# A change to a kernel

A Trainium2 kernel in raw Bass. Each change is traced through the code before it is run; then its result is given, and at the end why.

## The inputs

From the reference program:

~~~python
kernel_name = 'mk_audio_tower_d1_tok_audfeat768_r4_4eade9'
~~~

The reference program's inputs, by name, type and shape:

~~~text
x: float32 [128, 125, 192]
L0_tok_gamma: float32 [192]
L0_tok_beta: float32 [192]
L0_tok_w: float32 [192]
L0_tok_b: float32 [1]
L0_attn_w_qkv: float32 [192, 2304]
L0_attn_w_out: float32 [768, 192]
L0_attn_b_out: float32 [192]
L0_ffn_shared_gate: float32 [192, 384]
L0_ffn_shared_up: float32 [192, 384]
L0_ffn_shared_down: float32 [384, 192]
L0_ffn_routed_gate: float32 [3, 192, 384]
L0_ffn_routed_up: float32 [3, 192, 384]
L0_ffn_routed_down: float32 [3, 384, 192]
L0_ffn_router_w: float32 [192, 3]
L0_ffn_routing_bias: float32 [3]
~~~

## The kernel

This version passes the check below. Parts that the changes do not touch are left out, as marked.

~~~python
from contextlib import ExitStack
import concourse.bass as bass
from concourse import mybir
ALU = mybir.AluOpType
# ... lines 5 to 11 stand in the diff
DH = 64
TOPK = 2
class Group:
    def __init__(self, reg, off=0):
        self.reg, self.off = reg, off
    def __add__(self, n):
        return Group(self.reg, self.off + n)
    def count(self, per, k):
        fixed = self.off * per + k
        return fixed if self.reg is None else self.reg * per + fixed
    def index(self):
        return self.count(1, 0)
def wait(eng, sem, g, per, k):
    v = g.count(per, k)
    if not isinstance(v, int) or v > 0:
        eng.wait_ge(sem, v)
def wait_apart(eng, sem, g, per, k, passed):
    wait(eng, sem, g, per, k)
    eng.sem_inc(passed, 1)
def audio_tower_kernel(nc, x, gamma, beta, tok_w, tok_b, w_qkv, w_out, b_out, sh_gate, sh_up, sh_down,
                       rt_gate, rt_up, rt_down, router_w, routing_bias, out):
    B, N, D = x.shape
    KEEP = int(N * 0.7)
    GB = 4
    NG = B // GB
    TOK = GB * KEEP
    NT = 3
    TT = TOK // NT
    D1 = 128
    D2 = D - D1
    INNER = HEADS * DH
    E = rt_gate.shape[0]
    NE = E + 1
    I = sh_gate.shape[1]
    IC = I // 128
    HC = NE * IC
    QK = 2 * INNER // 128
    OC = INNER // 128
    HU = 4
    UNITS = GB * HEADS // HU
# ... lines 52 to 62 stand in the diff
             if b * KEEP < (t + 1) * TT and (b + 1) * KEEP > t * TT]
    NP = len(PAIRS)
    with ExitStack() as ctx:
        def sb(name, shape, dt=F32):
            return ctx.enter_context(nc.sbuf_tensor(name, shape, dt))
        def sem(name):
            return ctx.enter_context(nc.semaphore(name))
        w_hi = sb("w_hi", [128, 2, WC], F32R)
        w_lo = sb("w_lo", [128, 2, WC], F32R)
        w_down = sb("w_down", [128, NE, IC, D])
        w_o = sb("w_o", [128, OC, D])
        w_router = sb("w_router", [128, E, D])
        ident = sb("ident", [128, 128])
# ... lines 76 to 83 stand in the diff
        neg_half = sb("neg_half", [128, GB])
        eps = sb("eps", [128, GB])
        xt = sb("xt", [N, GB, D])
        xc = sb("xc", [N, GB, D])
        bst = sb("bst", [N, GB, 6])
        mv = sb("mv", [N, GB, 2])
        rstd = sb("rstd", [N, GB])
        neg_mean = sb("neg_mean", [N, GB])
# ... lines 92 to 98 stand in the diff
        acc = sb("acc", [TT, NT, D])
        xn = sb("xn", [TT, NT, D])
        xs = sb("xs", [TT, NT, 3 * 128], F32R)
# ... lines 102 to 104 left out
        xT = sb("xT", [128, 3, TOK], F32R)
        yT = sb("yT", [128, 3, TOK], F32R)
        qk = sb("qk", [128, QK, TOK])
        oT = qk[:, 0:OC, :]
        v1 = sb("v1", [KEEP, GB, HEADS, VW])
        def pairs_of(u):
            return [divmod(HU * (u // 2) + i, PH) for i in range(HU)]
        p = sb("p", [KEEP, 2, HU, KEEP])
# ... lines 113 to 123 stand in the diff
        pr = sb("pr", [TT, NT, E])
        cmp = sb("cmp", [TT, NT, 6])
        keep = sb("keep", [TT, NT, E])
        den = sb("den", [TT, NT, 2])
        rden = sb("rden", [TT, NT])
        cw = sb("cw", [TT, NT, E])
        ps = ctx.enter_context(nc.psum_tensor("ps", [128, 8, 512], F32))
        GU0 = 4
# ... lines 132 to 138 stand in the diff
            s_pe smax ssub sexp t_pe pte pv_pe orec onm ot_pe oev_a oev_d wo_pe h2s
            yt_pe yev_a yev_d gate_pe up_pe tanhs silus hts dn_pe comb
            passed_d passed_p
            rdot rz rexp rone rprob rcmp rkeep rden_s cws""".split()
        S = {n: sem("s_" + n) for n in names}
        def bank(k, parts, cols):
            return ps[0:parts, k, 0:cols]
        DVE_OUT = [n for n in range(NPR) if n % 4 == 3]
        ACT_OUT = [n for n in range(NPR) if n % 4 != 3]
        def copied(eng, g, n):
            d, a = sum(m <= n for m in DVE_OUT), sum(m <= n for m in ACT_OUT)
            wait(eng, S["prj_a"], g, len(ACT_OUT), a)
            wait(eng, S["prj_d"], g, len(DVE_OUT), d)
        TERMS = [("lo", 0, 0), ("hi", 0, 2), ("lo", 1, 1), ("hi", 1, 1), ("hi", 0, 0)]
        half = {"hi": w_hi, "lo": w_lo}
        CS = 4 * NT
        block = ctx.enter_context(nc.Block())
# ... lines 156 to 162 stand in the diff
                sp.dma_start(xt[:, :, :], src.rearrange("b n d -> n b d")).then_inc(S["ld_x"], 16)
            def load_piece(k):
                if k >= 2:
                    if k - 2 < NPQ:
                        sp.wait_ge(S["w_los_d"], k - 1)
# ... lines 168 to 174 stand in the diff
                    parts = [(gt, 0, I), (up, I, 2 * I)]
                for w, a, b in parts:
                    sp.dma_start(stage[:, k % 2, 0, a:b], w[0:D1, :]).then_inc(S[f"ld_w{k % 2}"], 16)
                    sp.dma_start(stage[0:D2, k % 2, 1, a:b], w[D1:D, :]).then_inc(S[f"ld_w{k % 2}"], 16)
                    sp.dma_start(stage[D2:2 * D2, k % 2, 1, a:b], w[D1:D, :]).then_inc(S[f"ld_w{k % 2}"], 16)
            def store(g):
                sp.wait_ge(S["comb"], g.count(CS, CS))
                v = g.index()
                flat = out.rearrange("b k d -> (b k) d")
# ... lines 184 to 197 stand in the diff
                load_piece(k)
            sp.dma_start(w_o[:, :, :], w_out.rearrange("(c p) d -> p c d", p=128)).then_inc(S["ld_small"], 16)
            sp.dma_start(w_down[:, 0, :, :], sh_down.rearrange("(c p) d -> p c d", p=128)).then_inc(S["ld_small"], 16)
# ... lines 201 to 216 stand in the diff
            step(Group(None, NG - 2), True, True, False)
            step(Group(None, NG - 1), True, False, False)
            store(Group(None, NG - 1))
            sp.wait_ge(S["st_out"], 16 * NG)
        @block.tensor
        def _(pe):
            mm = nc.tensor.matmul
            def rank_rows(g):
                wait(pe, S["f_score"], g, 1, 1)
                wait(pe, S["xev_d"], g + -1, 1, 1)
                for b in range(GB):
# ... lines 228 to 247 stand in the diff
                        last = mm(ps[:, banks[k], t * TT:(t + 1) * TT], xs[:, t, 128 * k:128 * (k + 1)].bitcast(F32),
                                  ident[0:TT, 0:TT], start=True, stop=True, is_transpose=True)
                    last.then_inc(done, 1)
# ... lines 251 to 257 stand in the diff
                wait(pe, S["xev_d"], g, 1, 1)
                for n in range(NPR):
                    bk = GU0 + n % 4
                    if n < 4:
                        wait(pe, S["comb"], g + -2, CS, CS)
                    else:
                        m = n - 4
                        if m in DVE_OUT:
# ... lines 266 to 297 stand in the diff
                    wait(pe, S["ssub"], g, UNITS, u - 1)
                r = DH * (u % 2)
                for i, (b, c) in enumerate(pairs_of(u)):
                    last = mm(ps[0:KEEP, u % 2, i * KEEP:(i + 1) * KEEP], qk[r:r + DH, c, KEEP * b:KEEP * (b + 1)],
                              qk[r:r + DH, QK // 2 + c, KEEP * b:KEEP * (b + 1)], start=True, stop=True)
                last.then_inc(S["s_pe"], 1)
            def transpose_p(g, u):
                wait(pe, S["sexp"], g, UNITS, u + 1)
                if u > 0:
                    wait(pe, S["pte"], g, UNITS, u)
                for k in range(HU):
                    last = mm(ps[0:KEEP, 2, k * KEEP:(k + 1) * KEEP], p[:, u % 2, k, :], ident[0:KEEP, 0:KEEP],
                              start=True, stop=True, is_transpose=True)
                last.then_inc(S["t_pe"], 1)
# ... lines 312 to 320 stand in the diff
                    last = mm(ps[0:KEEP, 3, i * VW:(i + 1) * VW], pT[:, u % 2, i, :], v1[:, b, 2 * c + u % 2, :],
                              start=True, stop=True)
                last.then_inc(S["pv_pe"], 1)
            def gate_up(g, c, projected):
                if c == 0:
                    wait(pe, S["yev_a"], g, 2, 2)
                    wait(pe, S["yev_d"], g, 1, 1)
                    if g.reg is None and g.off == 0:
                        pe.wait_ge(S["w_his"], NPW)
# ... lines 330 to 337 left out
                for up in range(2):
                    dst = bank(GU0 + 2 * (c % 2) + up, 128, TOK)
                    c0 = 3 * INNER + e * 2 * I + up * I + 128 * ic
                    for k, (hl, wc, xk) in enumerate(TERMS):
                        last = mm(dst, half[hl][:, wc, c0:c0 + 128], yT[:, xk, :], start=(k == 0), stop=(k == 4))
                    last.then_inc(S["up_pe" if up else "gate_pe"], 1)
            def down(g, n):
                t, pair = divmod(n, 2)
                if n == 0:
                    wait(pe, S["hts"], g, HC, HC)
                    if g.reg is None and g.off == 0:
                        pe.wait_ge(S["ld_small"], 16 * (1 + NE))
                if n >= 4:
                    wait(pe, S["comb"], g, CS, 2 * (n - 3))
                for e in range(2):
                    for c in range(IC):
                        ex = 2 * pair + e
                        last = mm(ps[0:TT, GU0 + n % 4, D * e:D * (e + 1)], hT[:, ex * IC + c, TT * t:TT * (t + 1)],
                                  w_down[:, ex, c, :], start=(c == 0), stop=(c == IC - 1))
                last.then_inc(S["dn_pe"], 1)
            def out_to_features(g, c):
# ... lines 359 to 363 left out
                for b in range(GB):
                    last = mm(ps[:, c % 2, KEEP * b:KEEP * (b + 1)], o[:, b * PH + c, :],
                              ident[0:KEEP, 0:KEEP], start=True, stop=True, is_transpose=True)
                last.then_inc(S["ot_pe"], 1)
            def project_out(g, nxt):
# ... lines 369 to 374 left out
                for t in range(NT):
                    dst = ps[0:TT, 1, t * D:(t + 1) * D] if t < NT - 1 else ps[0:TT, 2, 0:D]
                    for c in range(OC):
                        last = mm(dst, oT[:, c, TT * t:TT * (t + 1)], w_o[:, c, :], start=(c == 0), stop=(c == OC - 1))
                    if t >= NT - 2:
                        last.then_inc(S["wo_pe"], 1)
# ... lines 381 to 383 left out
                to_features((2, 0, 1), S["yt_pe"])
            def step(g, ffn, nxt, nxt2, attn=True):
# ... lines 386 to 410 stand in the diff
                    project_out(g, nxt)
                if nxt:
                    project(g + 1, g + 2 if nxt2 else None, g)
                elif attn:
                    experts_to_features(g)
# ... lines 416 to 422 stand in the diff
            with pe.Fori(1, NG - 2) as i:
                step(Group(i), True, True, True)
            step(Group(None, NG - 2), True, True, False)
            step(Group(None, NG - 1), True, False, False)
            step(Group(None, NG), True, False, False, attn=False)
        @block.scalar
        def _(act):
            af = nc.scalar.activation
# ... lines 431 to 443 stand in the diff
                af(xs[:, :, 0:D], xn[:, :, :], ACT.Copy).then_inc(S["x_hi"], 1)
            def high_part_experts(g, nxt):
                wait(act, S["y_norm"], g, 1, 1)
                if nxt:
                    wait(act, S["xt_pe"], g + 1, 3, 3)
                af(xs[:, :, 0:D], xn[:, :, :], ACT.Copy).then_inc(S["y_hi"], 1)
            def centre(g):
                wait(act, S["f_negmu"], g, 1, 1)
                wait(act, S["f_dot"], g, GB, 0)
                for b in range(GB):
                    af(xc[:, b, :], xt[:, b, :], ACT.Identity, bias=neg_mean[:, b:b + 1]).then_inc(S["f_xc"], 1)
            def features(dst, k, bk, src, g, done):
                wait(act, src, g, 3, k + 1)
# ... lines 457 to 468 stand in the diff
                af(v, v, ACT.Exp, scale=SCALE).then_inc(S["sexp"], 1)
            def copy_pT(g, u):
                wait(act, S["t_pe"], g, UNITS, u + 1)
                if u >= 2:
                    wait(act, S["pv_pe"], g, UNITS, u - 1)
                af(pT[:, u % 2, :, :], bank(2, KEEP, HU * KEEP).rearrange("q (a n) -> q a n", a=HU),
                   ACT.Copy).then_inc(S["pte"], 1)
# ... lines 476 to 480 left out
            def out_features(g, c):
                wait(act, S["ot_pe"], g, OC, c + 1)
                af(oT[:, c, :], bank(c % 2, 128, TOK), ACT.Copy).then_inc(S["oev_a"], 1)
            def router_exp(g):
                wait(act, S["rz"], g, 1, 1)
                af(ez[:, :, :], z[:, :, :], ACT.Exp, scale=-1.0).then_inc(S["rexp"], 1)
            def step(g, ffn, nxt, nxt2, attn=True):
                for s in range(UNITS + 1):
                    if ffn and s >= 1:
                        tanh_gate(g + -1, s - 1)
                    if attn and s < UNITS:
# ... lines 492 to 499 stand in the diff
                if nxt:
# ... lines 501 to 523 stand in the diff
            first = Group(None)
            split_weights(0)
# ... lines 526 to 540 stand in the diff
            step(Group(None, NG - 2), True, True, False)
            step(Group(None, NG - 1), True, False, False)
            step(Group(None, NG), True, False, False, attn=False)
        @block.vector
        def _(dve):
# ... lines 546 to 553 stand in the diff
                    v.bn_stats(bst[:, b, :], xt[:, b, :]).then_inc(S["f_bn"], 1)
                wait(dve, S["f_bn"], g, GB, GB)
                wait_apart(dve, S["f_eps"], g, 1, 0, S["passed_d"])
# ... lines 557 to 571 left out
            def rank(g, b):
# ... lines 573 to 578 left out
                wait(dve, S["f_rank"], g, 2 * GB, 2 * b)
                v.scalar_tensor_tensor(out=junk[:, 1, :], in0=row, scalar=s, in1=earlier[:, :], op0=ALU.is_equal,
                                       op1=ALU.mult, accum_out=rk[:, 1, b:b + 1]).then_inc(S["f_rank"], 1)
            def masks(g):
                wait(dve, S["f_rank"], g, 2 * GB, 2 * GB)
                v.tensor_tensor(rk[:, 2, :], rk[:, 0, :], rk[:, 1, :], ALU.add).then_inc(S["f_rk"], 1)
                wait(dve, S["f_rk"], g, 3, 1)
                v.tensor_scalar(rk[:, 3, :], rk[:, 2, :], float(KEEP), 4096.0, ALU.is_ge, ALU.mult).then_inc(S["f_rk"], 1)
# ... lines 587 to 598 stand in the diff
                wait_apart(dve, S[k + "_bn"], g, NT, NT, S["passed_d"])
                for t in range(NT):
                    v.bn_aggr(lmv[:, t, :], lst[:, t, :]).then_inc(S[k + "_aggr"], 1)
            def normalise(src, g, k, other, split):
# ... lines 603 to 605 left out
                for t in range(NT):
                    last = v.tensor_scalar(xn[:, t, :], src[:, t, :], lmv[:, t, 0:1], lrs[:, t:t + 1],
                                           ALU.subtract, ALU.mult)
                last.then_inc(S[k + "_norm"], 1)
            def features(dst, bk, src, g, done):
                wait(dve, src, g, 3, 2)
# ... lines 612 to 623 stand in the diff
                                AX_X, ALU.max).then_inc(S["smax"], 1)
            def shift_scores(g, u):
                wait(dve, S["smax"], g, UNITS, u + 1)
                if u >= 2:
                    wait(dve, S["t_pe"], g, UNITS, u - 1)
                v.tensor_tensor(p[:, u % 2, :, :], bank(u % 2, KEEP, HU * KEEP).rearrange("q (a m) -> q a m", a=HU),
                                mx[:, u % 2, :].unsqueeze(2).to_broadcast([KEEP, HU, KEEP]),
                                ALU.subtract).then_inc(S["ssub"], 1)
            def row_sums(g, u):
                wait(dve, S["pv_pe"], g, UNITS, u + 1)
                s = bank(3, KEEP, HU * VW).rearrange("q (a d) -> q a d", a=HU)
                v.reciprocal(rsum[:, u % 2, :], s[:, :, DH]).then_inc(S["orec"], 1)
            def normalise_out(g, u):
# ... lines 637 to 643 stand in the diff
                                ALU.mult).then_inc(S["onm"], 1)
            def gated(g, c):
# ... lines 646 to 655 left out
            def out_features(g, c):
                wait(dve, S["ot_pe"], g, OC, c + 1)
                v.tensor_copy(oT[:, c, :], bank(c % 2, 128, TOK)).then_inc(S["oev_d"], 1)
            def combine(g, n):
                t, pair = divmod(n, 2)
                if n == 0:
                    wait(dve, S["cws"], g, 1, 1)
                    wait(dve, S["st_out"], g, 16, 0)
                wait(dve, S["dn_pe"], g, 2 * NT, n + 1)
                bk = ps[0:TT, GU0 + n % 4, :]
                a = acc[:, t, :]
                def mine(k):
                    wait(dve, S["comb"], g, CS, 4 * t + k)
                if pair == 0:
                    v.tensor_tensor(a, bk[:, 0:D], h2[:, t, :], ALU.add).then_inc(S["comb"], 1)
                    mine(1)
                    v.scalar_tensor_tensor(out=a, in0=bk[:, D:2 * D], scalar=cw[:, t, 0:1], in1=a, op0=ALU.mult,
                                           op1=ALU.add).then_inc(S["comb"], 1)
                else:
                    mine(2)
                    v.scalar_tensor_tensor(out=a, in0=bk[:, 0:D], scalar=cw[:, t, 1:2], in1=a, op0=ALU.mult,
                                           op1=ALU.add).then_inc(S["comb"], 1)
                    mine(3)
                    v.scalar_tensor_tensor(out=a, in0=bk[:, D:2 * D], scalar=cw[:, t, 2:3], in1=a, op0=ALU.mult,
                                           op1=ALU.add).then_inc(S["comb"], 1)
# ... lines 681 to 709 left out
            def step(g, ffn, nxt, nxt2, attn=True):
                for s in range(UNITS + 1):
# ... lines 712 to 724 left out
                    if attn and s < UNITS:
                        row_max(g, s)
                    if ffn and s >= 2:
# ... lines 728 to 733 stand in the diff
                    gated(g + -1, HC - 1)
                if attn:
                    normalise_out(g, UNITS - 2)
                if ffn:
                    hidden(g + -1, HC - 1)
                if attn:
                    row_sums(g, UNITS - 1)
                    normalise_out(g, UNITS - 1)
# ... lines 742 to 748 stand in the diff
                if ffn:
                    combine(g + -1, 1)
                if nxt:
                    normalise(h, g + 1, "x", "y", g + -1)
                if ffn:
                    combine(g + -1, 2)
                if attn:
# ... lines 756 to 771 stand in the diff
                    residual(g)
                    ln_stats(h2, g, "y")
                if nxt:
# ... lines 775 to 793 left out
                if nxt:
                    projected(g + 1, 15)
                if attn:
# ... lines 797 to 804 stand in the diff
                                   op1=ALU.add, accum_out=score0[:, 0:1]).then_inc(S["c_bw"], 1)
            dve.wait_ge(S["c_bw"], 1)
            v.tensor_tensor(score0[:, 0:1], score0[:, 0:1], score0[:, 1:2], ALU.add).then_inc(S["c_s0"], 1)
            first = Group(None)
            dve.wait_ge(S["ld_bias"], 48)
# ... lines 810 to 814 left out
            dve.wait_ge(S["c_s0"], 1)
            score_stats(first)
# ... lines 817 to 829 stand in the diff
            features(xT, 3, S["xt_pe"], first, S["xev_d"])
            score_dots(first + 1)
            for n in DVE_OUT:
# ... lines 833 to 844 left out
        def _(pool):
# ... lines 846 to 851 left out
            q.affine_select(out=ident[:, :], in_=ident[:, :], compare_op=ALU.not_equal, fill=1.0, base=0,
                            pattern=[[-1, 128]], channel_multiplier=1).then_inc(S["c_ident"], 1)
            pool.wait_ge(S["c_mask"], 1)
            q.affine_select(out=earlier[:, :], in_=earlier[:, :], compare_op=ALU.is_gt, fill=0.0, base=0,
                            pattern=[[-1, N]], channel_multiplier=1).then_inc(S["c_mask"], 1)
# ... lines 857 to 864 stand in the diff
                wait(pool, S["f_scale"], g, 1, 0)
                q.tensor_tensor(rstd[:, :], mv[:, :, 1], eps[0:N, 0:GB], ALU.add).then_inc(S["f_eps"], 1)
                wait(pool, S["f_eps"], g, 1, 1)
                q.tensor_tensor(rstd[:, :], rstd[:, :], neg_half[0:N, 0:GB], ALU.pow).then_inc(S["f_rstd"], 1)
            def ln_rstd(g, k):
                wait(pool, S[k + "_aggr"], g, NT, NT)
                q.tensor_tensor(lrs[:, :], lmv[:, :, 1], eps[0:TT, 0:NT], ALU.add).then_inc(S[k + "_eps"], 1)
                wait(pool, S[k + "_eps"], g, 1, 1)
                q.tensor_tensor(lrs[:, :], lrs[:, :], neg_half[0:TT, 0:NT], ALU.pow).then_inc(S[k + "_rstd"], 1)
            def low_part(g, k):
                wait(pool, S[k + "_hi"], g, 1, 1)
# ... lines 876 to 883 stand in the diff
            def router_pick(g):
                wait(pool, S["rprob"], g, 1, 1)
                wait(pool, S["comb"], g, CS, 0)
# ... lines 887 to 889 left out
                q.tensor_tensor(cmp[:, :, 2], p1, p2, ALU.subtract).then_inc(S["rcmp"], 1)
                wait_apart(pool, S["rcmp"], g, 4, 1, S["passed_p"])
# ... lines 892 to 903 left out
                q.tensor_tensor(den[:, :, 0], keep[:, :, 0], keep[:, :, 1], ALU.add).then_inc(S["rkeep"], 1)
                wait(pool, S["rkeep"], g, 4, 3)
                q.tensor_tensor(den[:, :, 1], den[:, :, 0], keep[:, :, 2], ALU.add).then_inc(S["rkeep"], 1)
                wait(pool, S["rden_s"], g, 1, 1)
                q.tensor_tensor(cw[:, :, :], keep[:, :, :], rden[:, :].unsqueeze(2).to_broadcast([TT, NT, E]),
# ... lines 909 to 922 stand in the diff
                    ln_rstd(g, "y")
                if nxt:
                    residual_bias(g + 1)
                if attn:
                    low_part(g, "y")
# ... lines 928 to 939 stand in the diff
            step(Group(None, NG - 2), True, True, False)
            step(Group(None, NG - 1), True, False, False)
            step(Group(None, NG), True, False, False, attn=False)
# ... lines 943 to 963 left out
~~~

## The check

Each version is built for the chip and then run in the instruction-level simulator with its race detector on. The run must end, and the outputs must be finite and agree with the reference within bounds. A version can fail by a data race, a semaphore race, a deadlock, NaN or inf, wrong values, a read of memory that it has not written, or a refusal by the build. The simulator fills memory that was never written with NaN and refuses most reads of bytes that still belong to an earlier tile. The race detector takes semaphore waits and drains, with what follows from them, as order. Queue order serves between TensorE's matmuls and transposes, except in the row-tile case below; on another engine it does not order a compute instruction's write after an earlier compute instruction's read, whatever the distance. It also counts as data races, when nothing orders them, two engines on one PSUM bank and 32-partition quadrant, reads included; two matmuls from different row tiles of one tiling mode into one bank and quadrant; and two Pool instructions in which different Q7 cores both read or both write the same 16 partitions, the cores being counted from each operand's start partition. A wait on an engine's compute instruction covers its earlier compute instructions. Most reads of SBUF or PSUM bytes last written under another tensor's name are refused, padding included.

## Change 1, to the kernel above

~~~diff
--- before.py
+++ after.py
@@ -5,7 +5,9 @@
 ACT = mybir.ActivationFunctionType
 F32 = mybir.dt.float32
 F32R = mybir.dt.float32r
+F16 = mybir.dt.float16
 I16 = mybir.dt.int16
+U32 = mybir.dt.uint32
 AX_X = mybir.AxisListType.X
 LN_EPS = 1e-5
 HEADS = 12
@@ -52,11 +54,13 @@
     PH = HEADS // 2
     VH = INNER // 2
     VW = DH + 1
-    NPR = QK + 2 * GB
+    NV = 2 * NT
+    NPR = NV + QK
     WC = 3 * INNER + NE * 2 * I
     PIECE = 768
     NPQ = 3 * INNER // PIECE
     NPW = WC // PIECE
+    PIECES = [2, 0, 1] + list(range(NPQ, NPW))
     SCALE = DH ** -0.5
     assert TOK % NT == 0 and TOK <= 512 and NE * IC == UNITS and 2 * I == PIECE and E == 3 and TOPK == 2
     PAIRS = [(b, t) for b in range(GB) for t in range(NT)
@@ -76,8 +80,7 @@
         earlier = sb("earlier", [N, N])
         place = sb("place", [N, NP, TT], I16)
         gw = sb("gw", [128, D])
-        brow = sb("brow", [128, D])
-        wrow = sb("wrow", [128, D])
+        token = sb("token", [N, GB], F16)
         bias_o = sb("bias_o", [128, D])
         bias_r = sb("bias_r", [128, E])
         score0 = sb("score0", [128, 2])
@@ -92,7 +95,9 @@
         score = sb("score", [N, 3, GB])
         junk = sb("junk", [N, 2, N])
         rk = sb("rk", [N, 4, GB])
-        mask = sb("mask", [N, NP, TT])
+        row0 = sb("row0", [TT, NT])
+        idx = sb("idx", [TT, NT], U32)
+        mask = sb("mask", [N, NP, TT], F16)
         h = sb("h", [TT, NT, D])
         hb = sb("hb", [TT, NT, D])
         h2 = sb("h2", [TT, NT, D])
@@ -113,11 +118,16 @@
         pT = sb("pT", [KEEP, 2, HU, KEEP])
         mx = sb("mx", [KEEP, 2, HU])
         rsum = sb("rsum", [KEEP, 2, HU])
-        o = sb("o", [KEEP, GB * PH, 2 * DH])
+        o_v = sb("o_v", [128, GB * PH * 2 * DH])
+        o = o_v[0:KEEP, :].rearrange("q (n d) -> q n d", d=2 * DH)
+        vt = o_v[0:TT, 0:NT * HEADS * VW].rearrange("q (t n) -> q t n", t=NT)
+        vth = o_v[0:TT, 0:NT * HEADS * VW].rearrange("q (t a d) -> q t a d", t=NT, a=HEADS)
         hT = sb("hT", [128, HC, TOK])
         th = sb("th", [128, 2, TOK])
         stage = hT[:, :, :].rearrange("p c n -> p (c n)")[:, 0:4 * PIECE].rearrange(
             "p (r a n) -> p r a n", r=2, a=2)
+        spare = hT[:, :, :].rearrange("p c n -> p (c n)")[:, 4 * PIECE:4 * PIECE + 2 * D]
+        wrow, brow = spare[:, 0:D], spare[:, D:2 * D]
         z = sb("z", [TT, NT, E])
         rjunk = sb("rjunk", [TT, E, D])
         ez = sb("ez", [TT, NT, E])
@@ -132,7 +142,7 @@
         names = """ld_const ld_bias ld_w0 ld_w1 ld_x st_out ld_small
             c_ident c_mask c_ones c_neg c_gw c_bw c_s0 c_rw w_his w_los_d w_los_p
             f_bn f_aggr f_negmu f_eps f_rstd f_xc f_dot f_scale f_score f_bc f_rank f_rk f_mask
-            sel hev hbs
+            f_sel f_row f_idx ld_h ld_v v_ones hbs
             x_bn x_aggr x_eps x_rstd x_norm x_hi x_lo
             y_bn y_aggr y_eps y_rstd y_norm y_hi y_lo
             xt_pe xev_a xev_d prj prj_a prj_d
@@ -156,7 +166,7 @@
         @block.sync
         def _(sp):
             def bcast(dst, src, done):
-                sp.dma_start(dst[:, :], src.partition_broadcast(128)).then_inc(S[done], 16)
+                sp.dma_start(dst, src.partition_broadcast(128)).then_inc(S[done], 16)
             def load_x(g):
                 v = g.index()
                 src = x[v * GB:v * GB + GB] if isinstance(v, int) else x[bass.ds(v * GB, GB), :, :]
@@ -168,7 +178,8 @@
                     else:
                         sp.wait_ge(S["w_los_p"], k - 1 - NPQ)
                 if k < NPQ:
-                    parts = [(w_qkv[:, PIECE * k:PIECE * (k + 1)], 0, PIECE)]
+                    c = PIECES[k]
+                    parts = [(w_qkv[:, PIECE * c:PIECE * (c + 1)], 0, PIECE)]
                 else:
                     e = k - NPQ
                     gt, up = (sh_gate, sh_up) if e == 0 else (rt_gate[e - 1], rt_up[e - 1])
@@ -184,14 +195,14 @@
                 dst = flat[v * TOK:(v + 1) * TOK] if isinstance(v, int) else flat[bass.ds(v * TOK, TOK), :]
                 sp.dma_start(dst.rearrange("(t q) d -> q t d", t=NT), acc[:, :, :]).then_inc(S["st_out"], 16)
             load_x(Group(None))
-            bcast(gw, gamma, "ld_const")
+            bcast(gw[:, :], gamma, "ld_const")
             bcast(wrow, tok_w, "ld_const")
             bcast(brow, beta, "ld_const")
             sp.dma_start(score0[:, 1:2], tok_b.partition_broadcast(128)).then_inc(S["ld_const"], 16)
             load_piece(0)
             load_piece(1)
-            bcast(bias_o, b_out, "ld_bias")
-            bcast(bias_r, routing_bias, "ld_bias")
+            bcast(bias_o[:, :], b_out, "ld_bias")
+            bcast(bias_r[:, :], routing_bias, "ld_bias")
             sp.dma_start(rjunk[:, :, :].rearrange("q e d -> q (e d)"),
                          router_w.rearrange("d e -> (d e)").partition_broadcast(TT)).then_inc(S["ld_bias"], 16)
             for k in range(2, NPQ):
@@ -201,16 +212,26 @@
             for e in range(E):
                 sp.dma_start(w_down[:, e + 1, :, :],
                              rt_down[e].rearrange("(c p) d -> p c d", p=128)).then_inc(S["ld_small"], 16)
-            sp.wait_ge(S["sel"], 2)
+            sp.wait_ge(S["f_dot"], GB)
             load_x(Group(None, 1))
             for k in range(NPQ, NPW):
                 load_piece(k)
+            def align_v(g):
+                wait(sp, S["v_ones"], g, 1, 1)
+                copied(sp, g, NV - 1)
+                for b, t in PAIRS:
+                    lo, hi = max(b * KEEP, t * TT), min((b + 1) * KEEP, (t + 1) * TT)
+                    sp.dma_start(v1[lo - b * KEEP:hi - b * KEEP, b, :, :].rearrange("q a d -> q (a d)"),
+                                 vt[lo - t * TT:hi - t * TT, t, :]).then_inc(S["ld_v"], 16)
             def step(g, ffn, nxt, nxt2):
                 if nxt2:
-                    wait(sp, S["sel"], g + 1, 2, 2)
+                    wait(sp, S["f_dot"], g + 1, GB, GB)
                     load_x(g + 2)
                 if ffn:
                     store(g + -1)
+                if nxt:
+                    align_v(g + 1)
+            align_v(Group(None))
             step(Group(None), False, True, True)
             with sp.Fori(1, NG - 2) as i:
                 step(Group(i), True, True, True)
@@ -228,20 +249,14 @@
                     last = mm(ps[0:N, 3, b * N:(b + 1) * N], score[:, 2, b:b + 1].to_broadcast([N, N]),
                               ident[0:N, 0:N], start=True, stop=True, is_transpose=True)
                 last.then_inc(S["f_bc"], 1)
-            def select(g, tiles):
-                if 0 in tiles:
-                    wait(pe, S["f_mask"], g, GB, GB)
-                    wait(pe, S["ld_x"], g, 16, 16)
-                    wait(pe, S["pte"], g, UNITS, 0)
-                for t in tiles:
-                    if t == NT - 1:
-                        wait(pe, S["onm"], g, UNITS, 0)
+            def select(g):
+                wait(pe, S["f_mask"], g, GB, GB)
+                for t in range(NT):
                     mine = [n for n, (b, u) in enumerate(PAIRS) if u == t]
-                    dst = ps[0:TT, 2, t * D:(t + 1) * D] if t < NT - 1 else ps[0:TT, 3, 0:D]
                     for n in mine:
-                        last = mm(dst, mask[:, n, :], xt[:, PAIRS[n][0], :], start=(n == mine[0]), stop=(n == mine[-1]))
-                    if t >= NT - 2:
-                        last.then_inc(S["sel"], 1)
+                        last = mm(ps[0:TT, 3, 4 * t:4 * t + 1], mask[:, n, :], token[:, PAIRS[n][0]:PAIRS[n][0] + 1],
+                                  start=(n == mine[0]), stop=(n == mine[-1]))
+                last.then_inc(S["f_sel"], 1)
             def to_features(banks, done):
                 for k in range(3):
                     for t in range(NT):
@@ -251,7 +266,10 @@
             def tokens_to_features(g):
                 wait(pe, S["x_hi"], g, 1, 1)
                 wait(pe, S["x_lo"], g, 1, 1)
+                wait(pe, S["pte"], g, UNITS, 0)
+                wait(pe, S["onm"], g, UNITS, 0)
                 wait(pe, S["oev_a"], g, OC // 2, 0)
+                wait(pe, S["f_idx"], g, 1, 1)
                 to_features((2, 3, 0), S["xt_pe"])
             def project(g, rows, experts):
                 wait(pe, S["xev_a"], g, 2, 2)
@@ -266,32 +284,32 @@
                             wait(pe, S["prj_d"], g, len(DVE_OUT), DVE_OUT.index(m) + 1)
                         else:
                             wait(pe, S["prj_a"], g, len(ACT_OUT), ACT_OUT.index(m) + 1)
-                    if g.reg is None and g.off == 0:
-                        k = min(n * 128 // PIECE, NPQ - 1)
-                        if n in (0, PIECE // 128, QK):
-                            pe.wait_ge(S["w_his"], k + 1)
-                            pe.wait_ge(S["w_los_d"], k + 1)
-                    if n < QK:
+                    if g.reg is None and g.off == 0 and (n == 0 or n >= NV and (n - NV) % (PIECE // 128) == 0):
+                        k = 1 if n == 0 else 2 + (n - NV) // (PIECE // 128)
+                        pe.wait_ge(S["w_his"], k)
+                        pe.wait_ge(S["w_los_d"], k)
+                    if n >= NV:
+                        c = n - NV
                         dst = bank(bk, 128, TOK)
                     else:
-                        b, f = divmod(n - QK, 2)
-                        dst = bank(bk, KEEP, VH)
+                        t, f = divmod(n, 2)
+                        dst = bank(bk, TT, VH)
                     for k, (hl, wc, xk) in enumerate(TERMS):
                         w = half[hl]
-                        if n < QK:
-                            last = mm(dst, w[:, wc, 128 * n:128 * (n + 1)], xT[:, xk, :], start=(k == 0), stop=(k == 4))
+                        if n >= NV:
+                            last = mm(dst, w[:, wc, 128 * c:128 * (c + 1)], xT[:, xk, :], start=(k == 0), stop=(k == 4))
                         else:
                             c0 = 2 * INNER + VH * f
-                            last = mm(dst, xT[:, xk, KEEP * b:KEEP * (b + 1)], w[:, wc, c0:c0 + VH],
+                            last = mm(dst, xT[:, xk, TT * t:TT * (t + 1)], w[:, wc, c0:c0 + VH],
                                       start=(k == 0), stop=(k == 4))
                     last.then_inc(S["prj"], 1)
-                    if n == 6 and rows is not None:
+                    if n == 5 and rows is not None:
                         rank_rows(rows)
-                    if n == 15 and experts is not None:
+                    if n == 13 and experts is not None:
                         experts_to_features(experts)
             def scores(g, u):
                 if u == 0:
-                    copied(pe, g, QK - 1)
+                    copied(pe, g, NPR - 1)
                     wait(pe, S["yev_d"], g + -1, 1, 1)
                     wait(pe, S["yev_a"], g + -1, 2, 2)
                 if u >= 2:
@@ -312,9 +330,9 @@
             def weigh_v(g, u, ranked=False):
                 wait(pe, S["pte"], g, UNITS, u + 1)
                 if u == 0:
-                    copied(pe, g, NPR - 1)
+                    wait(pe, S["ld_v"], g, 16 * NP, 16 * NP)
                 if u == 0 and ranked:
-                    wait(pe, S["f_rank"], g + 1, 2 * GB, 2 * GB)
+                    wait(pe, S["f_idx"], g + 1, 1, 1)
                 if u > 0:
                     wait(pe, S["onm"], g, UNITS, u)
                 for i, (b, c) in enumerate(pairs_of(u)):
@@ -386,25 +404,25 @@
                 for s in range(UNITS + 1):
                     if attn and s < UNITS:
                         scores(g, s)
+                    if nxt and s == 0:
+                        select(g + 1)
                     if ffn and s >= 1:
                         gate_up(g + -1, s - 1, attn)
                     if attn and s >= 1:
                         transpose_p(g, s - 1)
                     if attn and s >= 2:
                         weigh_v(g, s - 2, nxt)
-                if nxt:
-                    select(g + 1, range(NT - 1))
+                if ffn:
+                    down(g + -1, 0)
                 if attn:
                     weigh_v(g, UNITS - 1)
                 if ffn:
-                    down(g + -1, 0)
-                if nxt:
-                    select(g + 1, [NT - 1])
+                    down(g + -1, 1)
                 for c in range(OC):
                     if attn:
                         out_to_features(g, c)
-                    if ffn and c + 1 < 2 * NT:
-                        down(g + -1, c + 1)
+                    if ffn and c + 2 < 2 * NT:
+                        down(g + -1, c + 2)
                 if nxt:
                     tokens_to_features(g + 1)
                 if attn:
@@ -416,7 +434,7 @@
             pe.wait_ge(S["c_ident"], 2)
             first = Group(None)
             rank_rows(first)
-            select(first, range(NT))
+            select(first)
             tokens_to_features(first)
             project(first, first + 1, None)
             step(first, False, True, True)
@@ -431,13 +449,8 @@
             def split_weights(k):
                 loads = sum(3 if m < NPQ else 6 for m in range(k % 2, k + 1, 2))
                 act.wait_ge(S[f"ld_w{k % 2}"], 16 * loads)
-                af(w_hi[:, :, PIECE * k:PIECE * (k + 1)], stage[:, k % 2, :, :], ACT.Copy).then_inc(S["w_his"], 1)
-            def copy_selected(g):
-                wait(act, S["sel"], g, 2, 1)
-                wait(act, S["hbs"], g, 1, 0)
-                af(h[:, 0:2, :], ps[0:TT, 2, 0:2 * D].rearrange("q (t d) -> q t d", t=2), ACT.Copy).then_inc(S["hev"], 1)
-                wait(act, S["sel"], g, 2, 2)
-                af(h[:, 2, :], ps[0:TT, 3, 0:D], ACT.Copy).then_inc(S["hev"], 1)
+                c = PIECES[k]
+                af(w_hi[:, :, PIECE * c:PIECE * (c + 1)], stage[:, k % 2, :, :], ACT.Copy).then_inc(S["w_his"], 1)
             def high_part_tokens(g):
                 wait(act, S["x_norm"], g, 1, 1)
                 wait(act, S["yt_pe"], g + -1, 3, 0)
@@ -457,12 +470,12 @@
                 af(dst[:, k, :], bank(bk, 128, TOK), ACT.Copy).then_inc(done, 1)
             def projected(g, n):
                 wait(act, S["prj"], g, NPR, n + 1)
-                if n < QK:
-                    af(qk[:, n, :], bank(GU0 + n % 4, 128, TOK), ACT.Copy).then_inc(S["prj_a"], 1)
+                if n >= NV:
+                    af(qk[:, n - NV, :], bank(GU0 + n % 4, 128, TOK), ACT.Copy).then_inc(S["prj_a"], 1)
                 else:
-                    b, f = divmod(n - QK, 2)
-                    af(v1[:, b, f * 6:f * 6 + 6, 0:DH],
-                       bank(GU0 + n % 4, KEEP, VH).rearrange("q (a d) -> q a d", d=DH), ACT.Copy).then_inc(S["prj_a"], 1)
+                    t, f = divmod(n, 2)
+                    af(vth[:, t, f * 6:f * 6 + 6, 0:DH],
+                       bank(GU0 + n % 4, TT, VH).rearrange("q (a d) -> q a d", d=DH), ACT.Copy).then_inc(S["prj_a"], 1)
             def exponentials(g, u):
                 wait(act, S["ssub"], g, UNITS, u + 1)
                 v = p[:, u % 2, :, :]
@@ -492,8 +505,8 @@
                         exponentials(g, s)
                     if attn and s >= 1:
                         copy_pT(g, s - 1)
-                if nxt:
-                    copy_selected(g + 1)
+                    if not ffn and s % 3 == 1 and s < UNITS:
+                        split_weights(NPQ + s // 3)
                 if attn:
                     out_features(g, 0)
                     out_features(g, 2)
@@ -501,23 +514,24 @@
                     high_part_tokens(g + 1)
                 if attn:
                     out_features(g, 4)
+                if nxt:
+                    features(xT, 0, 2, S["xt_pe"], g + 1, S["xev_a"])
+                    features(xT, 2, 0, S["xt_pe"], g + 1, S["xev_a"])
                 if nxt2:
                     centre(g + 2)
                 if nxt:
-                    features(xT, 0, 2, S["xt_pe"], g + 1, S["xev_a"])
-                    features(xT, 2, 0, S["xt_pe"], g + 1, S["xev_a"])
                     for n in ACT_OUT[0:5]:
                         projected(g + 1, n)
                 if attn:
                     high_part_experts(g, nxt)
                 if nxt:
-                    for n in ACT_OUT[5:12]:
+                    for n in ACT_OUT[5:11]:
                         projected(g + 1, n)
                 if attn:
                     features(yT, 0, 2, S["yt_pe"], g, S["yev_a"])
                     features(yT, 2, 1, S["yt_pe"], g, S["yev_a"])
                 if nxt:
-                    for n in ACT_OUT[12:]:
+                    for n in ACT_OUT[11:]:
                         projected(g + 1, n)
                 if attn:
                     router_exp(g)
@@ -526,15 +540,12 @@
             centre(first)
             for k in range(1, NPQ):
                 split_weights(k)
-            copy_selected(first)
             high_part_tokens(first)
             centre(first + 1)
             features(xT, 0, 2, S["xt_pe"], first, S["xev_a"])
             features(xT, 2, 0, S["xt_pe"], first, S["xev_a"])
             for n in ACT_OUT:
                 projected(first, n)
-            for k in range(NPQ, NPW):
-                split_weights(k)
             step(first, False, True, True)
             with act.Fori(1, NG - 2) as i:
                 step(Group(i), True, True, True)
@@ -546,8 +557,9 @@
             v = nc.vector
             def split_low(k):
                 dve.wait_ge(S["w_his"], k + 1)
-                v.tensor_tensor(w_lo[:, :, PIECE * k:PIECE * (k + 1)], stage[:, k % 2, :, :],
-                                w_hi[:, :, PIECE * k:PIECE * (k + 1)].bitcast(F32), ALU.subtract).then_inc(S["w_los_d"], 1)
+                c = PIECES[k]
+                v.tensor_tensor(w_lo[:, :, PIECE * c:PIECE * (c + 1)], stage[:, k % 2, :, :],
+                                w_hi[:, :, PIECE * c:PIECE * (c + 1)].bitcast(F32), ALU.subtract).then_inc(S["w_los_d"], 1)
             def score_stats(g):
                 wait(dve, S["ld_x"], g, 16, 16)
                 for b in range(GB):
@@ -587,12 +599,20 @@
                 wait(dve, S["f_rk"], g, 3, 2)
                 v.tensor_tensor(rk[:, 3, :], rk[:, 3, :], rk[:, 2, :], ALU.add).then_inc(S["f_rk"], 1)
                 wait(dve, S["f_rk"], g, 3, 3)
-                wait(dve, S["sel"], g, 2, 0)
+                wait(dve, S["f_sel"], g, 1, 0)
                 for b in range(GB):
                     mine = [n for n, (c, t) in enumerate(PAIRS) if c == b]
                     a, z_ = mine[0], mine[-1] + 1
                     v.tensor_scalar(mask[:, a:z_, :], place[:, a:z_, :], rk[:, 3, b:b + 1], None,
                                     ALU.is_equal).then_inc(S["f_mask"], 1)
+            def kept_numbers(g):
+                wait(dve, S["f_sel"], g, 1, 1)
+                wait(dve, S["f_row"], g, 1, 1)
+                wait(dve, S["ld_h"], g, 16 * NT, 0)
+                v.tensor_tensor(idx[:, :], ps[0:TT, 3, 0:4 * NT].rearrange("q (t c) -> q t c", c=4)[:, :, 0], row0[:, :],
+                                ALU.add).then_inc(S["f_idx"], 1)
+                wait(dve, S["f_idx"], g, 1, 1)
+                v.tensor_scalar(row0[:, :], row0[:, :], float(GB * N), None, ALU.add).then_inc(S["f_row"], 1)
             def ln_stats(src, g, k):
                 for t in range(NT):
                     v.bn_stats(lst[:, t, :], src[:, t, :]).then_inc(S[k + "_bn"], 1)
@@ -612,12 +632,12 @@
                 v.tensor_copy(dst[:, 1, :], bank(bk, 128, TOK)).then_inc(done, 1)
             def projected(g, n):
                 wait(dve, S["prj"], g, NPR, n + 1)
-                if n < QK:
-                    v.tensor_copy(qk[:, n, :], bank(GU0 + n % 4, 128, TOK)).then_inc(S["prj_d"], 1)
+                if n >= NV:
+                    v.tensor_copy(qk[:, n - NV, :], bank(GU0 + n % 4, 128, TOK)).then_inc(S["prj_d"], 1)
                 else:
-                    b, f = divmod(n - QK, 2)
-                    v.tensor_copy(v1[:, b, f * 6:f * 6 + 6, 0:DH],
-                                  bank(GU0 + n % 4, KEEP, VH).rearrange("q (a d) -> q a d", d=DH)).then_inc(S["prj_d"], 1)
+                    t, f = divmod(n, 2)
+                    v.tensor_copy(vth[:, t, f * 6:f * 6 + 6, 0:DH],
+                                  bank(GU0 + n % 4, TT, VH).rearrange("q (a d) -> q a d", d=DH)).then_inc(S["prj_d"], 1)
             def row_max(g, u):
                 wait(dve, S["s_pe"], g, UNITS, u + 1)
                 v.tensor_reduce(mx[:, u % 2, :], bank(u % 2, KEEP, HU * KEEP).rearrange("q (a m) -> q a m", a=HU),
@@ -637,7 +657,7 @@
                 s = bank(3, KEEP, HU * VW).rearrange("q (a d) -> q a d", a=HU)
                 wait(dve, S["orec"], g, UNITS, u + 1)
                 if u == 0:
-                    wait(dve, S["ot_pe"], g, OC, 0)
+                    wait(dve, S["ld_v"], g, 16 * NP, 16 * NP)
                 k = HU * (u // 2)
                 v.tensor_tensor(o[:, k:k + HU, DH * (u % 2):DH * (u % 2 + 1)], s[:, :, 0:DH],
                                 rsum[:, u % 2, :].unsqueeze(2).to_broadcast([KEEP, HU, DH]),
@@ -728,6 +748,8 @@
                         hidden(g + -1, s - 2)
                     if attn and s < UNITS:
                         shift_scores(g, s)
+                    if nxt and s == 0:
+                        kept_numbers(g + 1)
                 if attn:
                     row_sums(g, UNITS - 2)
                 if ffn:
@@ -742,7 +764,7 @@
                 if ffn:
                     combine(g + -1, 0)
                 if nxt:
-                    wait(dve, S["hev"], g + 1, 2, 2)
+                    wait(dve, S["ld_h"], g + 1, 16 * NT, 16 * NT)
                     ln_stats(h, g + 1, "x")
                 if attn:
                     out_features(g, 1)
@@ -756,16 +778,16 @@
                     out_features(g, 3)
                 if ffn:
                     combine(g + -1, 3)
-                if ffn:
-                    combine(g + -1, 4)
-                if attn:
-                    out_features(g, 5)
                 if nxt2:
                     score_stats(g + 2)
                 if ffn:
+                    combine(g + -1, 4)
+                if attn:
+                    out_features(g, 5)
+                if nxt:
+                    features(xT, 3, S["xt_pe"], g + 1, S["xev_d"])
+                if ffn:
                     combine(g + -1, 5)
-                if nxt:
-                    features(xT, 3, S["xt_pe"], g + 1, S["xev_d"])
                 if nxt2:
                     score_dots(g + 2)
                 if attn:
@@ -797,8 +819,6 @@
                     features(yT, 0, S["yt_pe"], g, S["yev_d"])
                 if nxt2:
                     masks(g + 2)
-                if nxt:
-                    projected(g + 1, 19)
             dve.wait_ge(S["ld_const"], 16 * 4)
             v.tensor_tensor(gw[:, :], gw[:, :], wrow[:, :], ALU.mult).then_inc(S["c_gw"], 1)
             v.tensor_tensor_reduce(out=brow[:, :], in0=brow[:, :], in1=wrow[:, :], scale=1.0, scalar=0.0, op0=ALU.mult,
@@ -817,13 +837,15 @@
             split_low(0)
             score_dots(first)
             split_low(1)
-            dve.wait_ge(S["c_mask"], 2 + NP)
+            dve.wait_ge(S["c_mask"], 2 + NP + 1)
             for b in range(GB):
                 rank(first, b)
             masks(first)
+            v.memset(row0[:, :], 0.0).then_inc(S["f_row"], 1)
+            kept_numbers(first)
             for k in range(2, NPQ):
                 split_low(k)
-            dve.wait_ge(S["hev"], 2)
+            dve.wait_ge(S["ld_h"], 16 * NT)
             ln_stats(h, first, "x")
             normalise(h, first, "x", "y", first + -1)
             score_stats(first + 1)
@@ -857,8 +879,8 @@
             for n, (b, t) in enumerate(PAIRS):
                 q.iota(place[:, n, :], pattern=[[1, TT]], base=TT * t - KEEP * b,
                        channel_multiplier=0).then_inc(S["c_mask"], 1)
-            for b in range(GB):
-                q.memset(v1[:, b, :, DH], 1.0).then_inc(S["c_ones"], 1)
+            q.iota(token[:, :], pattern=[[N, GB]], base=0, channel_multiplier=1,
+                   allow_small_or_imprecise_dtypes=True).then_inc(S["c_mask"], 1)
             pool.wait_ge(S["c_neg"], 2)
             def score_rstd(g):
                 wait(pool, S["f_aggr"], g, GB, GB)
@@ -876,8 +898,18 @@
                 q.tensor_tensor(xs[:, :, D:D + D2], xn[:, :, D1:D], xs[:, :, D1:D].bitcast(F32), ALU.subtract)
                 q.tensor_tensor(xs[:, :, 2 * 128:3 * 128], xn[:, :, 0:D1], xs[:, :, 0:D1].bitcast(F32),
                                 ALU.subtract).then_inc(S[k + "_lo"], 1)
+            def gather(g):
+                wait(pool, S["f_idx"], g, 1, 1)
+                wait(pool, S["hbs"], g, 1, 0)
+                wait_apart(pool, S["x_norm"], g, 1, 0, S["passed_p"])
+                for t in range(NT):
+                    pool.indirect_dma_start(h[:, t, :], None, x.rearrange("b n d -> (b n) d"),
+                                            bass.IndirectOffsetOnAxis(ap=idx[:, t:t + 1], axis=0)).then_inc(S["ld_h"], 16)
+            def ones_of_v(g):
+                wait_apart(pool, S["ot_pe"], g, OC, 0, S["passed_p"])
+                q.memset(vth[:, :, :, DH], 1.0).then_inc(S["v_ones"], 1)
             def residual_bias(g):
-                wait(pool, S["hev"], g, 2, 2)
+                wait(pool, S["ld_h"], g, 16 * NT, 16 * NT)
                 wait(pool, S["h2s"], g, 2, 0)
                 q.tensor_tensor(hb[:, :, :], h[:, :, :], bias_o[0:TT, :].unsqueeze(1).to_broadcast([TT, NT, D]),
                                 ALU.add).then_inc(S["hbs"], 1)
@@ -909,14 +941,21 @@
                                 ALU.mult).then_inc(S["cws"], 1)
             def split_low(k):
                 pool.wait_ge(S["w_his"], k + 1)
-                q.tensor_tensor(w_lo[:, :, PIECE * k:PIECE * (k + 1)], stage[:, k % 2, :, :],
-                                w_hi[:, :, PIECE * k:PIECE * (k + 1)].bitcast(F32), ALU.subtract).then_inc(S["w_los_p"], 1)
+                c = PIECES[k]
+                q.tensor_tensor(w_lo[:, :, PIECE * c:PIECE * (c + 1)], stage[:, k % 2, :, :],
+                                w_hi[:, :, PIECE * c:PIECE * (c + 1)].bitcast(F32), ALU.subtract).then_inc(S["w_los_p"], 1)
             def step(g, ffn, nxt, nxt2, attn=True):
+                if nxt:
+                    gather(g + 1)
                 if ffn:
                     router_pick(g + -1)
+                else:
+                    for k in range(NPQ, NPW):
+                        split_low(k)
                 if nxt:
                     ln_rstd(g + 1, "x")
                     low_part(g + 1, "x")
+                    ones_of_v(g + 1)
                 if nxt2:
                     score_rstd(g + 2)
                 if attn:
@@ -928,12 +967,12 @@
             first = Group(None)
             score_rstd(first)
             pool.wait_ge(S["ld_bias"], 48)
+            gather(first)
+            ones_of_v(first)
             ln_rstd(first, "x")
             low_part(first, "x")
             score_rstd(first + 1)
             residual_bias(first)
-            for k in range(NPQ, NPW):
-                split_low(k)
             step(first, False, True, True)
             with pool.Fori(1, NG - 2) as i:
                 step(Group(i), True, True, True)
~~~

### Trace

1. The diff, in order.
- Names: F16, U32; NV = 2*NT, NPR = NV+QK; PIECES reorders the qkv weight pieces.
- Buffers: `brow`/`wrow` become views of hT (`spare`); token, row0 and idx are new; mask becomes F16; o becomes a view of `o_v`, with vt/vth as further views.
- Semaphores: sel/hev go; f_sel, f_row, f_idx, ld_h, ld_v and v_ones come.
- SP: load_x waits move to f_dot; `align_v` copies vt into v1 by DMA.
- PE: select writes one column per tile in bank 3; V projections come first; the waits of scores and weigh_v change; down is reordered.
- ACT: copy_selected is removed; split_weights of pieces 3 and up move into step; centre moves.
- DVE: kept_numbers; ld_h waits; reorderings.
- Pool: token iota, gather by indirect DMA, ones_of_v; split_low moves into step.

2. Constants. HEADS = 12 and DH = 64 give INNER = 768. PIECE = 768, so I = 384 and IC = 3. E = 3 gives NE = 4. UNITS = 4*12/4 = 12, HC = 12 and QK = 12. Then NPQ = 3, WC = 2304+3072 = 5376, NPW = 7, NV = 6 and NPR = 18. DVE_OUT = 3, 7, 11, 15, and ACT_OUT has 14 entries, so slices 0:5, 5:11 and 11: cover it. The removed `projected(g + 1, 19)` matches NPR = 18.

3. Aliases. Does vt fit in `o_v`? NT*HEADS*VW = 2340 against 3072 columns, so it does. Are the vt bytes still being read when o is written? normalise_out(u = 0) now waits `ld_v` to 16*NP, so the copies out are complete. Are o's bytes still being read when vt is next filled? ones_of_v waits `ot_pe` for the previous group, and ACT's V writes follow tokens_to_features, which PE issues after the transposes. `spare` starts at column 3072, past the stage, and stays under the same tensor name. These close.

4. Token numbers. token[n, b] = n + N*b stays below 512 for N up to 128, exact in fp16. The mask has one match per output row, so the fp32 sum is exact. select's three groups share bank 3 but finish one after another, so a later start clears only bits. DVE reads them after f_sel. weigh_v(0) waits f_idx before rewriting the bank, and tokens_to_features waits it too. For the first group, memset makes f_row 1 and kept_numbers needs 1; for the second it needs 2, which the row0 update gives. idx is rewritten only after ld_h of the group before.

5. gather. `h` is rewritten after hbs (Pool's reader) and x_norm (DVE's last reader). Its consumers wait `ld_h` at the full 16*NT. The Trainium skill's DMA page says only the full count means that the data has landed, and the full total over all three DMAs is awaited. Closed. load_x(g+2) waits f_dot; the lines of score_dots that wait for xc are left out, so that link is not settled here.

6. Startup of SP. After load_x(1) it issues `for k in range(NPQ, NPW): load_piece(k)`, that is k = 3, 4, 5, 6, and only later `align_v(Group(None))`; the definitions between issue nothing. Inside load_piece:
- k = 3: k-2 = 1 < 3, waits w_los_d >= 2.
- k = 4: waits w_los_d >= 3.
- k = 5: the else branch, w_los_p >= 5-1-3 = 1.
- k = 6: w_los_p >= 6-1-3 = 2.
DVE gives w_los_d = 3 in its prologue. The w_los_p increments come from Pool's split_low(3) and split_low(4).

7. Pool. In step(first) it runs gather(1), then `for k in range(NPQ, NPW): split_low(k)`. gather(1) needs f_idx = 2, which PE's select(1) and DVE's kept_numbers(1) at s = 0 supply. split_low(3) needs w_his >= 4 and split_low(4) needs w_his >= 5.

8. ACT. The prologue splits pieces 0, 1 and 2, so w_his = 3; the prologue loop for NPQ..NPW is gone. In step(first), `if not ffn and s % 3 == 1 and s < UNITS: split_weights(NPQ + s // 3)` gives s = 1: piece 3, s = 4: piece 4, s = 7: piece 5, s = 10: piece 6. So w_his = 5 needs ACT to reach the end of s = 4. Can it get there before align_v?

9. PE in step(first). s = 0: scores(0), select(1). s = 1: scores(1), transpose_p(0). s = 2: scores(2), transpose_p(1), weigh_v(0). weigh_v(0) holds `wait(pe, S["ld_v"], g, 16 * NP, 16 * NP)`, which for group 0 is ld_v >= 16*NP. Only align_v(first) increments ld_v that far. PE therefore stops at s = 2 until SP reaches align_v.

10. ACT against that. s = 1: exponentials(1), copy_pT(0), split_weights(3); piece 3 is loaded by then, so w_his = 4. Pool's split_low(3) makes w_los_p = 1 and SP issues load_piece(5). s = 2: exponentials(2), copy_pT(1). s = 3: exponentials(3) needs ssub >= 4, which needs scores(3), which PE issues after weigh_v(0). copy_pT(2) would also need pv_pe >= 1, from weigh_v(0) itself. ACT stops at s = 3, and split_weights(4) at s = 4 is not issued.

11. Closing the loop. SP in load_piece(6) waits w_los_p >= 2; Pool's split_low(4) waits w_his >= 5; ACT's split_weights(4) lies behind exponentials(3); that lies behind PE's weigh_v(0); that waits ld_v; ld_v comes from align_v(first), behind load_piece(6) on SP. Could another line raise any of these? w_los_p comes only from Pool's split_low, w_his only from split_weights, and the printed calls have been listed. SP's queue waits in order, so align_v cannot overtake. The cycle has no exit.

12. Remaining places. Moving rank_rows to n = 5 and experts to n = 13 changes no bank. The vth ones column is disjoint from the ACT and DVE writes at 0:DH. Neither yields an earlier fault among the printed lines.

13. Weighing. The cycle of SP, Pool, ACT, PE and back to SP arises in the first step on every schedule, from fixed counts. No certain race precedes it. The forecast is a hang in step(first), with SP waiting at load_piece(6) and PE at weigh_v(0).

Verdict before the run: it deadlocks (chance of passing: 3 in 100).

### Result

The version deadlocked.

~~~text
DeadlockException: Deadlock detected!
simulate(): machine quiescent with 14 timeline(s) still parked — deadlock:
  Core 0: ACT waits for DVE, DVE waits for PE, PE waits for SP, SP waits for PL, PL waits for ACT.
  The program has branches, so an instruction said to be still to come may never run.
  Core 0: ACT is stuck at I-2679 (Activation, kernel.py:482): s_ssub (Sem160) is 3 and must be >= 4. DVE I-3523 (TensorTensor, kernel.py:649) would add 1, but comes 5 instructions after I-3515, where DVE is stuck; 44 more instructions would add to it.
  Core 0: DVE is stuck at I-
~~~

## Trying a fix

Steps 9 to 11 found it. ACT's `s_ssub` stays 3, wanting 4; PE waits for SP at `ld_v`, SP for Pool at `load_piece(6)`; the message is cut at DVE. The `align_v` copies must precede `load_piece(5)` and `load_piece(6)`, whose staging slots are freed inside the step.

~~~diff
--- before.py
+++ after.py
@@ -215,5 +215,5 @@
             sp.wait_ge(S["f_dot"], GB)
             load_x(Group(None, 1))
-            for k in range(NPQ, NPW):
+            for k in range(NPQ, NPQ + 2):
                 load_piece(k)
             def align_v(g):
@@ -233,4 +233,6 @@
                     align_v(g + 1)
             align_v(Group(None))
+            for k in range(NPQ + 2, NPW):
+                load_piece(k)
             step(Group(None), False, True, True)
             with sp.Fori(1, NG - 2) as i:
~~~

Pieces 3 and 4 need only DVE's prologue splits, and `align_v(Group(None))` needs only the first group's V projections and `v_ones`, so neither waits for the step. PE then passes `weigh_v(0)` and ACT reaches its splits at s = 4, 7 and 10. Load order and semaphore counts stay the same. The risk is a race in the new gather, the shared `o_v` or left-out lines that the hang hid; the printed waits make that the smaller chance. Chance of passing: 76 in 100.

The patched version passed the check.

The run confirms that issuing the `ld_v` copies earlier removes the hang; the patched version was not run on a chip. The patch cures the fault. "must precede `load_piece(5)`" is false: that piece needs `w_los_p` >= 1, which step 10 shows supplied at s = 1, so only `load_piece(6)` had to follow. Piece 5's load now sits behind the V projections. Placing `align_v(Group(None))` between pieces 5 and 6 would also serve.

## Why change 1 failed

A queue that waits in order can satisfy another engine's wait only if none of the waits that it holds before the satisfying instruction depends on work behind that engine's wait. The rule comes from the code's queue order and counts. Before the change, `weigh_v` waited for ACT's and DVE's own copies into `v1`, not for SP, and ACT split pieces 3 to 6 before its `step`. A chip would hang too: the Trainium skill's page on debugging hangs names an unsatisfiable set of semaphore waits as a cause.

The trace in hindsight. Steps 9 to 11 decided it, and the message bears them out. Recounted: NPR 18, 14 ACT outputs, 2340 of 3072 columns, waits 2, 3, 1, 2; all hold.

Step 11 leaves DVE out of its chain, though step 10 names `ssub`. Step 5 left the xc link open because the score_dots lines are not printed; the patched version keeps `f_dot` as the wait before `load_x`, so its pass settles that for the simulator. The same pass shows that the hang hid no further fault that this check finds.

To carry over. When a change makes one queue deliver what another engine waits for, or moves work that feeds that queue's earlier waits, follow each earlier wait on the queue back through its producers and see whether any of them lies behind the wait that the queue is to satisfy.
